# A change to a kernel

A Trainium2 kernel in raw Bass. Each change is traced through the code before it is run; then its result is given, and at the end why.

## The inputs

From the reference program:

~~~python
kernel_name = 'mk_adaln_d2_jaxref_r8_7abfa1'
~~~

The reference program's inputs, by name, type and shape:

~~~text
L0_attn_x: float32 [1, 1024, 256]
L0_attn_Wq: float32 [256, 256]
L0_attn_bq: float32 [256]
L0_attn_Wk: float32 [256, 256]
L0_attn_bk: float32 [256]
L0_attn_Wv: float32 [256, 256]
L0_attn_bv: float32 [256]
L0_attn_Wg: float32 [256, 256]
L0_attn_bg: float32 [256]
L0_attn_Wo: float32 [256, 256]
L0_attn_bo: float32 [256]
L0_ffn_gate_W_packed: int32 [2048, 128]
L0_ffn_gate_scales: float32 [2048, 8]
L0_ffn_up_W_packed: int32 [2048, 128]
L0_ffn_up_scales: float32 [2048, 8]
L0_ffn_down_W_packed: int32 [256, 1024]
L0_ffn_down_scales: float32 [256, 64]
L0_c: float32 [1, 256]
L0_wmod: float32 [256, 1536]
L1_attn_Wq: float32 [256, 256]
L1_attn_bq: float32 [256]
L1_attn_Wk: float32 [256, 256]
L1_attn_bk: float32 [256]
L1_attn_Wv: float32 [256, 256]
L1_attn_bv: float32 [256]
L1_attn_Wo: float32 [256, 256]
L1_attn_bo: float32 [256]
L1_ffn_ln1_w: float32 [256]
L1_ffn_ln2_w: float32 [256]
L1_ffn_Wq: float32 [256, 256]
L1_ffn_Wk: float32 [256, 256]
L1_ffn_Wv: float32 [256, 256]
L1_ffn_Wo: float32 [256, 256]
L1_ffn_A: float32 [256, 16]
L1_ffn_B: float32 [16, 1024]
L1_ffn_W_in_base: float32 [1024, 256]
L1_ffn_W_up_base: float32 [1024, 256]
L1_ffn_W_down: float32 [256, 1024]
L1_c: float32 [1, 256]
L1_wmod: float32 [256, 1536]
~~~

## The kernel

This version passes the check below. Parts that the changes do not touch are left out, as marked.

~~~python
from contextlib import ExitStack
import numpy as np
import concourse.bass as bass
from concourse import mybir
ALU = mybir.AluOpType
ACT = mybir.ActivationFunctionType
AX = mybir.AxisListType.X
F32 = mybir.dt.float32
F32R = mybir.dt.float32r
BF16 = mybir.dt.bfloat16
I32 = mybir.dt.int32
U16 = mybir.dt.uint16
P = 128
T = 1024
D = 256
H = 16
DH = D // H
NT = T // P
KC = D // P
HALF = 512
NH = T // HALF
CHUNK = 64
F0, F1 = 2048, 1024
FC = (F0 // P, F1 // P)
FC_BASE = (0, F0 // P)
R = 16
VW = P + 8
PARTS_ROWS = 96
NEG = -1.0e30
BLOCKS = [(0, 0), (0, 1), (1, 0), (1, 1), (2, 0), (2, 1), (3, 1), (3, 0)]
GROUPS = H // 4
def p1_banks():
    banks = []
    for blk, (g, c) in enumerate(BLOCKS):
        for ch in range(c + 1):
            for qt in range(4 * c, 4 * c + 4):
                w = min(HALF, (qt + 1) * P - ch * HALF)
                k = HALF // w
                for h0 in range(0, 4, k):
                    banks.append((blk, g, c, qt, ch, w, h0, k))
    return banks
BANKS = p1_banks()
BANKS_END = [max(i for i, x in enumerate(BANKS) if x[0] == blk) + 1 for blk in range(len(BLOCKS))]
STEPS = [(blk, g, c, kt) for blk, (g, c) in enumerate(BLOCKS) for kt in range(4 * c + 4)]
STEPS_END = [max(i for i, x in enumerate(STEPS) if x[0] == blk) + 1 for blk in range(len(BLOCKS))]
FULL = [blk for blk, (g, c) in enumerate(BLOCKS) if c == 1]
SPARE = len(STEPS) - 12
def p2_cols(c, kt):
    q0 = max(kt * P, c * HALF)
    return q0, (c + 1) * HALF - q0
def is_diag(c, kt):
    return kt // 4 == c
WT_BANK = (6, 7, 6, 7, 6, 6, 7, 0, 1, 6, 7, 0)
KV_BANK = (2, 3, 6)
RING = 3
def attention_order():
# ... lines 57 to 62 left out
    loaded = [None] * len(BLOCKS)
# ... lines 64 to 67 left out
    def in_ring(what, i, cost):
        nonlocal used, pe
        b = used % RING
        pe = max(pe, freed[b]) + cost
        order.append((what, i, b, holder[b]))
        holder[b] = (what, i)
        used += 1
        return b
    def ready_score():
        if scores == 2 * len(STEPS):
            return None
        i, half = divmod(scores, 2)
        blk = STEPS[i][0]
        if loaded[blk] is None:
            return None
        t = max(pair_free[half], loaded[blk])
        if i >= 2:
            if values < i - 1:
                return None
            t = max(t, value_end[i - 2])
        return t
    def ready_value():
        if values == len(STEPS) or (values, 1) not in ex:
            return None
        blk, _, c, kt = STEPS[values]
        return max(ex[(values, 1)] + hop, copied if kt == 0 else 0.0)
    while values < len(STEPS) or maxima or outs:
        choice = []
        ring = freed[used % RING]
        if maxima:
            choice.append((max(maxima[0][0], ring), 0, "rowmax"))
        if outs:
            choice.append((max(outs[0][0], ring), 1, "out"))
        if banks < len(BANKS):
            choice.append((ring, 2, "max"))
        t = ready_value()
        if t is not None:
            choice.append((t, 3, "value"))
        t = ready_score()
        if t is not None:
            choice.append((t, 4, "score"))
        now = [x for x in choice if x[0] <= pe]
        t, _, what = min(now, key=lambda x: x[1]) if now else min(choice)
        pe = max(pe, t)
        if what == "max":
            blk, g, c, qt, ch, w, h0, k = BANKS[banks]
            b = in_ring("max", banks, k * (w / 2.4 + 14 + 58 * (ch == qt // 4)))
            dve = max(dve, pe + hop) + 157 + 1.04 * k * w
            freed[b] = dve + hop
            banks += 1
            if banks == BANKS_END[blk]:
                if c == 1:
                    dve += 250
                maxima.append((dve + 1700, blk))
        elif what == "rowmax":
            blk = maxima.pop(0)[1]
            b = in_ring("rowmax", blk, 80)
            act = max(act, pe + hop) + 255
            freed[b] = act + hop
            loaded[blk] = act + 3300
        elif what == "out":
            blk = outs.pop(0)[1]
# ... lines 130 to 155 left out
ORDER = attention_order()
def build(nc, a, out):
    ctx = ExitStack()
    with ctx:
        def sb(name, shape, dt=F32):
            return ctx.enter_context(nc.sbuf_tensor(name, shape, dt))
        def sem(name):
            return ctx.enter_context(nc.semaphore(name))
        def overlay(*groups):
            made, most, size = [], 0, {F32: 4, F32R: 4, I32: 4, BF16: 2, U16: 2}
            for group in groups:
                with ExitStack() as e:
                    made.append([e.enter_context(nc.sbuf_tensor(*x)) for x in group])
                most = max(most, sum(int(np.prod(x[1][1:])) * size[x[2]] for x in group))
            sb("hold_" + groups[0][0][0], [P, most // 4], F32)
            return made
# ... lines 172 to 203 left out
        part_sets = [[parts[:, 0], parts[:, 1], other[:, 0], other[:, 1]] for other in (parts2, parts3)]
# ... lines 205 to 247 left out
        psum = ctx.enter_context(nc.psum_tensor("psum", [P, 8, HALF], F32))
        bank = [psum[:, i, :] for i in range(8)]
        scr = nc.dram_tensor("parts_scratch", [4, P, 3, T], BF16, kind="Internal").ap()
        names = """ld_x ld_vec ld_wmod0 ld_wmod0b ld_raw0 ld_bias ld_rope ld_packed ld_scales ld_wmod1
            ld_raw1 ld_raw2 ld_a ld_b
            idz ident_ok const_ok vp_ones kr_ones a_rep_ok b_zero
            silu_c mod_mm mod_cp mod_1 mod_2 mod_ok vec_t vec_ok s4 nib_ok
            wt_t wt_hi wt_lo
            ln_stats ln_mv ln_ve ln_sd ln_rs ln_xn ln_t ln_f ln_hi ln_hl
            pj vj qk_b v_b g_b rp_t1 rp_t2 rp_add el_ex el_f sg
            q_t q_e kv kmd cu oc cd cr ca att_w
            att_t at_e wo_m ysem bt x_upd
            qt sp_h sp_r sp_m sp_l pw qr_ld0 qr_ld1 qr_ld2 qr_ld3 vp_e
            p1_s p1_mx m_max m_step m_t m_c m_ld0 m_ld1 s2 ex pv ob ot at_r
            u_t ss_ok ss_ve ss_sd ss_rs dg rb_m rb_ok a_f a_hi_s woa_m woa_ok ab
            z_m z_ok ha_m mm_f mm_h mm_ok bst h_f h_hi_s h_ok fs
            dq w_sc wf_t wf_h wf_l g_m u_m gl_s it_s it_h it_l fdn out_done""".split()
        names += [f"nat{i}" for i in range(FC[1])]
        S = {n: sem(n) for n in names}
        block = ctx.enter_context(nc.Block())
        @block.sync
        def _(sp):
            def load(dst, src, s):
                sp.dma_start(dst, src).then_inc(S[s], 16)
            xin = a["L0_attn_x"].rearrange("o (t p) d -> p (o t) d", p=P)
            load(x[:, 0:4, :], xin[:, 0:4, :], "ld_x")
# ... lines 274 to 304 left out
            load(a_nat[:, :, :], a["L1_ffn_A"].rearrange("(o p) r -> p o r", p=P), "ld_a")
            sp.wait_ge(S["b_zero"], 1)
            for i in range(3):
                load(b_raw[32 * i:32 * i + R, :], a["L1_ffn_B"], "ld_b")
            sp.wait_ge(S["mod_mm"], 2)
            load(wmod1[:, :, :], a["L1_wmod"].rearrange("(c p) n -> p c n", p=P), "ld_wmod1")
            sp.wait_ge(S["wt_t"], 9)
            for i, n in enumerate("qkvo"):
                load(raw[:, i], a[f"L1_ffn_W{n}"].rearrange("(o p) k -> p o k", p=P), "ld_raw2")
            def parts_out(l, dt):
                for is_k in range(2):
                    w2 = 2 * dt + is_k
                    sp.wait_ge(S["sp_l"], 2 * (4 * l + w2 + 1))
                    sp.dma_start(scr[w2], part_sets[l][w2][:, :, :]).then_inc(S["pw"], 16)
            def spread(l, gp):
                dt, four = divmod(gp, 2)
                if four == 0:
                    sp.wait_ge(S["pw"], 16 * (4 * l + 2 * dt + 2))
                for is_k, (dst, order) in enumerate([(qr, (0, 1, 0, 1, 0, 2)), (kr, (1, 1, 2, 2, 0, 1))]):
                    for slot, part in enumerate(order):
                        sp.dma_start(dst[DH * slot:DH * (slot + 1), 4 * gp:4 * gp + 4, :],
                                     scr[2 * dt + is_k, 4 * DH * four:4 * DH * (four + 1), part, :].rearrange(
                                         "(h d) t -> d h t", d=DH)).then_inc(S[f"qr_ld{gp}"], 16)
            def row_max(l, blk):
                n = len(BLOCKS) * l + blk
                g, c = BLOCKS[blk]
                sp.wait_ge(S["m_c"], n + 1)
                for j in range(4):
                    sp.dma_start(qr[PARTS_ROWS:PARTS_ROWS + 3, 4 * g + j, c * HALF:(c + 1) * HALF],
                                 m3T[12 * j:12 * j + 12, n % 2, :]).then_inc(S[f"m_ld{n % 2}"], 16)
            for l in range(2):
                parts_out(l, 0)
                spread(l, 0)
                spread(l, 1)
                parts_out(l, 1)
                row_max(l, 0)
                spread(l, 2)
                row_max(l, 1)
                spread(l, 3)
                for blk in range(2, len(BLOCKS)):
                    row_max(l, blk)
            sp.wait_ge(S["s2"], 2 * 2 * len(STEPS))
            sp.wait_ge(S["p1_s"], 2 * len(BANKS))
            for f in range(FC[1]):
                for m, n in enumerate(["W_in_base", "W_up_base"]):
                    load(nat[:, m * F0 + f * D:m * F0 + (f + 1) * D],
# ... lines 351 to 354 left out
            for v in range(4):
                sp.wait_ge(S["x_upd"], 12 + v + 1)
                sp.dma_start(xout[:, 2 * v:2 * v + 2, :], x[:, 2 * v:2 * v + 2, :]).then_inc(S["out_done"], 16)
            sp.wait_ge(S["out_done"], 64)
        @block.tensor
        def _(pe):
            def mm3(dst, st_hi, st_lo, mv_hi, mv_lo, first, last):
                pe.matmul(dst, st_hi, mv_hi, start=first, stop=False)
                pe.matmul(dst, st_hi, mv_lo, start=False, stop=False)
                return pe.matmul(dst, st_lo, mv_hi, start=False, stop=last)
            def weight(i, src, split_before=0):
                b = bank[WT_BANK[i]]
                if split_before:
                    pe.wait_ge(S["wt_lo"], split_before)
                for kc in range(KC):
                    for o in range(KC):
                        m = pe.transpose(b[:, kc * D + o * P:kc * D + (o + 1) * P],
                                         src[:, o, kc * P:(kc + 1) * P], ident[:, :])
                m.then_inc(S["wt_t"], 1)
            def layer_norm(n):
                for u in range(4):
                    half, dt = divmod(u, 2)
                    pe.wait_ge(S["ln_xn"], 8 * n + 4 * half + 4)
                    if n == 1 and u == 3:
                        pe.wait_ge(S["mod_cp"], 4)
                    for j in range(4):
                        m = pe.transpose(bank[u][:, j * P:(j + 1) * P],
                                         xn[:, 4 * half + j, dt * P:(dt + 1) * P], ident[:, :])
                    m.then_inc(S["ln_t"], 1)
            def token_major(t, dst, c0, c1):
                for kc in range(KC):
                    m = mm3(dst, h_hi[:, kc, t * P:(t + 1) * P], h_lo[:, kc, t * P:(t + 1) * P],
                            w_hi[:, kc, c0:c1], w_lo[:, kc, c0:c1], kc == 0, kc == KC - 1)
                return m
            def attention_transposes(k):
                for u in range(4):
                    half, dt = divmod(u, 2)
                    pe.wait_ge(S["att_w"], 8 * k + (4 * half + 4 if k == 0 else 8))
                    for j in range(4):
                        m = pe.transpose(bank[(6, 7, 0, 1)[u]][:, j * P:(j + 1) * P],
                                         att[:, 4 * half + j, dt * P:(dt + 1) * P], ident[:, :])
                    m.then_inc(S["att_t"], 1)
            def out_projection(k):
                for u in range(4):
                    half, dt = divmod(u, 2)
                    pe.wait_ge(S["at_e"], 4 * k + 2 * half + 2)
                    for kc in range(KC):
                        m = pe.matmul(bank[2 + u][:, :], woT[k][:, kc, dt * P:(dt + 1) * P],
                                      attT[k][:, kc, half * HALF:(half + 1) * HALF],
                                      start=kc == 0, stop=kc == KC - 1)
                    m.then_inc(S["wo_m"], 1)
            def update(r):
                for v in range(4):
                    pe.wait_ge(S["ysem"], 4 * r + 2 * (v // 2) + 2)
                    if v >= 2:
                        pe.wait_ge(S["x_upd"], 4 * r + v - 1)
                    for j in range(2):
                        for dt in range(KC):
                            m = pe.transpose(bank[6 + v % 2][:, j * D + dt * P:j * D + (dt + 1) * P],
                                             y[:, dt, (2 * v + j) * P:(2 * v + j + 1) * P], ident[:, :])
                    m.then_inc(S["bt"], 1)
# ... lines 416 to 433 left out
            def mlp_in(f, n):
                i, half = divmod(n, 2)
                N = 2 * FC_BASE[f] + n
# ... lines 437 to 459 left out
            def mlp_down(f, n):
                i, half = divmod(n, 2)
                N = 2 * FC_BASE[f] + n
                b = i % 2
                pe.wait_ge(S["it_l"], N + 1)
                for dt in range(KC):
                    w = slice(4 * P + dt * P, 4 * P + (dt + 1) * P)
                    m = mm3(bank[2 * half + dt][:, :], wf_hi[:, b, w], wf_lo[:, b, w],
                            it_hi[:, N % 2, :], it_lo[:, N % 2, :], i == 0, i == FC[f] - 1)
                m.then_inc(S["fdn"], 1)
            def mlp(f):
                units = 2 * FC[f]
                for n in range(units + 1):
                    if n < units:
                        mlp_in(f, n)
                    if n >= 1:
                        mlp_down(f, n - 1)
                    if n % 2 == 0 and n // 2 + 1 < FC[f]:
                        mlp_weights(f, n // 2 + 1)
# ... lines 479 to 481 left out
            def modulation(wmod, l, b, j):
                for kc in range(KC):
                    m = pe.matmul(bank[b][:, j:j + 1], wmod[:, kc, j * P:(j + 1) * P], silc[:, l, kc:kc + 1],
                                  start=kc == 0, stop=kc == KC - 1)
                return m
# ... lines 487 to 511 left out
            def q_transpose(t):
                pe.wait_ge(S["el_f"], t + 1)
                if t >= 2:
                    pe.wait_ge(S["q_e"], t - 1)
                elif t == 0:
                    pe.wait_ge(S["ln_f"], 4)
                for dt in range(KC):
                    m = pe.transpose(bank[t % 2][:, dt * P:(dt + 1) * P], qk[:, t, dt * P:(dt + 1) * P], ident[:, :])
                m.then_inc(S["q_t"], 1)
            def kv_chunk(c):
                t, r = divmod(c, 2)
                rows = slice(CHUNK * r, CHUNK * (r + 1))
                pe.wait_ge(S["el_f"], t + 1)
                if c == 3:
                    pe.wait_ge(S["cu"], 1)
                elif c > 3:
                    pe.wait_ge(S["kmd"], c - 3)
                for f in range(2):
                    m = pe.matmul(bank[KV_BANK[c % 3]][:, f * VW:(f + 1) * VW],
                                  qk[rows, t, D + f * P:D + (f + 1) * P], v1[rows, t, f, :], start=True, stop=True)
                m.then_inc(S["kv"], 1)
            def out_chunk(c):
                t, r = divmod(c, 2)
                rows = slice(CHUNK * r, CHUNK * (r + 1))
                pe.wait_ge(S["cu"], c + 1)
                pe.wait_ge(S["q_e"], t + 1)
                if r == 0 and t >= 2:
                    pe.wait_ge(S["ca"], t - 1)
                for f in range(2):
                    m = pe.matmul(bank[4 + t % 2][rows, f * VW:(f + 1) * VW],
                                  qT[:, f, c * CHUNK:(c + 1) * CHUNK], cum[:, c % 4, f, :], start=True, stop=True)
                m.then_inc(S["oc"], 1)
# ... lines 544 to 590 left out
            for t in range(NT):
                pe.wait_ge(S["ln_hl"], 8 + 2 * (t // 4) + 2)
                if t >= 2:
                    pe.wait_ge(S["qk_b"], 8 + t - 1)
                    pe.wait_ge(S["vp_e"], t - 1)
                token_major(t, bank[4 + 2 * (t % 2)][:, :], 0, 512).then_inc(S["pj"], 1)
                token_major(t, bank[5 + 2 * (t % 2)][:, 0:D], 512, 768).then_inc(S["vj"], 1)
            pe.wait_ge(S["ln_f"], 12)
            for w in range(8):
                dt, is_k, half = w // 4, (w // 2) % 2, w % 2
                pe.wait_ge(S["rp_add"], 8 + 4 * half + 4)
                if w >= 4:
                    pe.wait_ge(S["sp_r"], w - 3)
                for j in range(4):
                    c0 = is_k * D + dt * P
                    m = pe.transpose(bank[w % 4][:, j * P:(j + 1) * P], qk[:, 4 * half + j, c0:c0 + P], ident[:, :])
                m.then_inc(S["qt"], 1)
            def attention(l):
                pe.wait_ge(S["sp_r"], 8 * l + 8)
                pe.wait_ge(S["vp_e"], 8 * l + 8)
                pe.wait_ge(S["kr_ones"], 1)
                pe.wait_ge(S["const_ok"], 1)
                def bank_free(before):
                    if before is None:
                        return
                    what, i = before
                    if what == "max":
                        pe.wait_ge(S["p1_mx"], len(BANKS) * l + i + 1)
                    elif what == "rowmax":
                        pe.wait_ge(S["m_c"], len(BLOCKS) * l + i + 1)
                    else:
                        pe.wait_ge(S["att_w"], 8 * (l + 1) + i + 1)
                groups = []
                for what, i, *at in ORDER:
                    if what == "max":
                        blk, g, c, qt, ch, w, h0, k = BANKS[i]
                        if g not in groups:
                            groups.append(g)
                            pe.wait_ge(S[f"qr_ld{g}"], 16 * 12 * (l + 1))
                        bank_free(at[1])
                        diag = ch == qt // 4
                        for j in range(k):
                            h = 4 * g + h0 + j
                            b = bank[at[0]][:, j * w:(j + 1) * w]
                            m = pe.matmul(b, qr[0:PARTS_ROWS, h, qt * P:(qt + 1) * P],
                                          kr[0:PARTS_ROWS, h, ch * HALF:ch * HALF + w], start=True, stop=not diag)
                            if diag:
                                m = pe.matmul(b[:, w - P:w], identb[:, :], tri[:, :], start=False, stop=True)
                        m.then_inc(S["p1_s"], 1)
                    elif what == "rowmax":
                        n = len(BLOCKS) * l + i
                        pe.wait_ge(S["m_step"], 4 * n + 4)
                        bank_free(at[1])
                        pe.transpose(bank[at[0]][:, :].bitcast(BF16)[0:48, 0:P],
                                     m3[:, n % 2, :, :, :].rearrange("p a b c -> p (a b c)"), identb[:, :]
                                     ).then_inc(S["m_t"], 1)
                    elif what == "score":
                        blk, gp, c, kt = STEPS[i]
                        n = 2 * (len(STEPS) * l + i) + at[0]
                        q0, w = p2_cols(c, kt)
# ... lines 651 to 675 left out
                    elif what == "out":
# ... lines 677 to 681 left out
                        m.then_inc(S["ot"], 1)
                pe.wait_ge(S["p1_mx"], len(BANKS) * (l + 1))
            attention(0)
            attention_transposes(1)
# ... lines 686 to 710 left out
                m.then_inc(S["u_t"], 1)
            for half in range(2):
                pe.wait_ge(S["dg"], 4 * half + 4)
                pe.matmul(bank[4 + half][:, :], ones[:, :], t1[:, half, :], start=True, stop=True
                          ).then_inc(S["rb_m"], 1)
            for w in range(8):
                dt, is_k, half = w // 4, (w // 2) % 2, w % 2
                pe.wait_ge(S["ln_hl"], 12 + 2 * half + 2)
                if w >= 4:
                    pe.wait_ge(S["sp_r"], 8 + w - 3)
                tok = slice(half * HALF, (half + 1) * HALF)
                for kc in range(KC):
                    c0 = is_k * D + dt * P
                    m = mm3(bank[w % 4][:, :], w_hi[:, kc, c0:c0 + P], w_lo[:, kc, c0:c0 + P],
                            h_hi[:, kc, tok], h_lo[:, kc, tok], kc == 0, kc == KC - 1)
                m.then_inc(S["qt"], 1)
            pe.wait_ge(S["rb_ok"], 2)
            for t in range(NT):
                if t >= 2:
                    pe.wait_ge(S["vp_e"], 8 + t - 1)
                token_major(t, bank[5 + 2 * (t % 2)][:, 0:D], 512, 768).then_inc(S["vj"], 1)
            attention(1)
# ... lines 733 to 754 left out
        def _(act):
            def weight_hi(i, dst, off):
                act.wait_ge(S["wt_t"], i + 1)
                act.copy(dst[:, :, off:off + D], bank[WT_BANK[i]][:, :].rearrange("p (c k) -> p c k", c=KC)
                         ).then_inc(S["wt_hi"], 1)
            def layer_norm_std(n):
                act.wait_ge(S["ln_ve"], n + 1)
                act.activation(sd[:, :], ve[:, :], ACT.Sqrt).then_inc(S["ln_sd"], 1)
            def layer_norm_mod(n):
                l, second = divmod(n, 2)
                act.wait_ge(S["mod_ok"], (1, 2, 3, 3)[n])
                for u in range(4):
                    half, dt = divmod(u, 2)
                    act.wait_ge(S["ln_t"], 4 * n + u + 1)
                    act.activation(hT[:, dt, half * HALF:(half + 1) * HALF], bank[u][:, :], ACT.Identity,
                                   scale=onep[:, l, 6 * second + 2 + dt:6 * second + 3 + dt],
                                   bias=mod[:, l, 6 * second + dt:6 * second + dt + 1]).then_inc(S["ln_f"], 1)
            def attention_out(k):
                for u in range(4):
                    half, dt = divmod(u, 2)
                    act.wait_ge(S["att_t"], 4 * k + u + 1)
                    b, dst = bank[(6, 7, 0, 1)[u]], attT[k][:, dt, half * HALF:(half + 1) * HALF]
                    if k == 1:
                        q = act.activation(dst, b[:, :], ACT.Identity, bias=vec[:, 3, dt:dt + 1])
                    else:
                        q = act.copy(dst, b[:, :])
                    q.then_inc(S["at_e"], 1)
            def projected(k):
                act.wait_ge(S["mod_ok"], k + 2)
                for u in range(4):
                    half, dt = divmod(u, 2)
                    act.wait_ge(S["wo_m"], 4 * k + u + 1)
                    act.activation(y[:, dt, half * HALF:(half + 1) * HALF], bank[2 + u][:, :], ACT.Identity,
                                   scale=gate[:, k, 4 + dt:5 + dt], bias=gbo[:, k, dt:dt + 1]).then_inc(S["ysem"], 1)
            def v_copy(l):
                for t in range(NT):
                    act.wait_ge(S["vj"], 8 * (l + 1) + t + 1)
                    if l == 0 and t == 0:
                        act.wait_ge(S["vp_ones"], 1)
                    act.copy(vp[:, t, :, 0:DH], bank[5 + 2 * (t % 2)][:, 0:D].rearrange("p (h d) -> p h d", h=H)
                             ).then_inc(S["vp_e"], 1)
            def split(l):
                def middle(w):
                    act.wait_ge(S["sp_r"], 8 * l + w + 1)
                    n, half = divmod(w, 2)
                    act.copy(part_sets[l][n][:, (1, 2)[n % 2], half * HALF:(half + 1) * HALF], rest[:, w % 2, :]
                             ).then_inc(S["sp_m"], 1)
                for w in range(9):
                    if w < 8:
                        n, half = divmod(w, 2)
                        act.wait_ge(S["qt"], 8 * l + w + 1)
                        if l == 1:
                            act.wait_ge(S["pw"], 16 * (n + 1))
                        act.copy(part_sets[l][n][:, (0, 1)[n % 2], half * HALF:(half + 1) * HALF], bank[w % 4][:, :]
                                 ).then_inc(S["sp_h"], 1)
                    if w >= 1:
                        middle(w - 1)
            def mlp_operand_hi(u):
                half, dt = divmod(u, 2)
                act.wait_ge(S["h_f"], u + 1)
                act.copy(h_hi[:, dt, half * HALF:(half + 1) * HALF], t2[:, u % 2, :]).then_inc(S["h_hi_s"], 1)
            def attention(l):
                for what, i, *at in ORDER:
                    if what == "score":
                        blk, gp, c, kt = STEPS[i]
                        n = 2 * (len(STEPS) * l + i) + at[0]
                        w = p2_cols(c, kt)[1]
                        if i == 0 and at[0] == 0:
                            act.wait_ge(S["pw"], 16 * (4 * l + 4))
                        act.wait_ge(S["s2"], n + 1)
                        if n >= 4:
                            act.wait_ge(S["pv"], n - 3)
                        b = 4 + 2 * at[0]
                        act.activation(pt[:, n % 4, :, 0:w], psum[:, b:b + 2, 0:w], ACT.Exp, scale=0.25
                                       ).then_inc(S["ex"], 1)
                        if l == 1 and at[0] == 1 and i - SPARE in (1, 3, 5, 7):
                            mlp_operand_hi((i - SPARE) // 2)
                    elif what == "rowmax":
                        n = len(BLOCKS) * l + i
                        act.wait_ge(S["m_t"], n + 1)
                        if n >= 2:
# ... lines 836 to 838 left out
                    elif what == "copy":
                        n = 8 * l + i
                        act.wait_ge(S["pv"], 2 * (len(STEPS) * l + STEPS_END[i]))
                        if n >= 2:
                            act.wait_ge(S["ot"], n - 1)
                        act.copy(osb[:, n % 2, :], bank[3][:, :]).then_inc(S["ob"], 1)
            def mlp_weights_hi(f, i):
                n = FC_BASE[f] + i
                if n >= 2:
                    act.wait_ge(S["fdn"], 2 * (n - 1))
                for k, (b, c0, c1) in enumerate([(6, 0, 512), (7, 512, 768)]):
                    act.wait_ge(S["wf_t"], 2 * n + k + 1)
                    act.copy(wf_hi[:, i % 2, c0:c1], bank[b][:, 0:c1 - c0]).then_inc(S["wf_h"], 1)
            def mlp(f, func):
                units = 2 * FC[f]
                for n in range(units + 1):
                    N = 2 * FC_BASE[f] + n
# ... lines 856 to 943 left out
        def _(ve_):
            dve = ve_
            def weight_lo(i, n, off):
                dve.wait_ge(S["wt_hi"], i + 1)
                dve.tensor_tensor(w_lo[:, :, off:off + D], bank[WT_BANK[i]][:, :].rearrange("p (c k) -> p c k", c=KC),
                                  w_hi[:, :, off:off + D].bitcast(F32), ALU.subtract).then_inc(S["wt_lo"], 1)
            def layer_norm_stats(n, t0):
                for t in range(t0, t0 + 2):
                    if n == 0:
                        dve.wait_ge(S["ld_x"], 32)
                    else:
                        dve.wait_ge(S["x_upd"], 4 * (n - 1) + t // 2 + 1)
                    dve.bn_stats(stats[:, t, :], x[:, t, :]).then_inc(S["ln_stats"], 1)
                for t in range(max(t0 - 2, 0), NT if t0 == NT - 2 else t0):
                    dve.wait_ge(S["ln_stats"], 8 * n + t + 1)
                    dve.bn_aggr(mv[:, t, :], stats[:, t, :]).then_inc(S["ln_mv"], 1)
            def layer_norm(n):
                dve.wait_ge(S["ln_mv"], 8 * n + 8)
                dve.tensor_scalar(ve[:, :], mv[:, :, 1], 1e-5, None, ALU.add).then_inc(S["ln_ve"], 1)
                dve.wait_ge(S["ln_sd"], n + 1)
                dve.reciprocal(rs[:, :], sd[:, :]).then_inc(S["ln_rs"], 1)
                dve.wait_ge(S["ln_rs"], n + 1)
                for t in range(NT):
                    dve.tensor_scalar(xn[:, t, :], x[:, t, :], mv[:, t, 0:1], rs[:, t:t + 1],
                                      ALU.subtract, ALU.mult).then_inc(S["ln_xn"], 1)
            def halves(n):
                for u in range(5):
                    if u < 4:
                        half, dt = divmod(u, 2)
                        dve.wait_ge(S["ln_f"], 4 * n + u + 1)
                        tok = slice(half * HALF, (half + 1) * HALF)
                        dve.tensor_copy(h_hi[:, dt, tok], hT[:, dt, tok]).then_inc(S["ln_hi"], 1)
                    if u >= 1:
                        half, dt = divmod(u - 1, 2)
# ... lines 978 to 981 left out
            def modulation_copy(i, l, b, c0, c1):
                dve.wait_ge(S["mod_mm"], i + 1)
                dve.tensor_copy(mod[:, l, c0:c1], bank[b][:, c0:c1]).then_inc(S["mod_cp"], 1)
            def modulation_first():
                modulation_copy(0, 0, 5, 0, 4)
                dve.wait_ge(S["mod_cp"], 1)
                dve.tensor_scalar(onep[:, 0, 0:4], mod[:, 0, 0:4], 1.0, None, ALU.add).then_inc(S["mod_ok"], 1)
# ... lines 989 to 1005 left out
            def pairs(ap, l, i):
                if l == 0:
                    return ap.rearrange("p (h j two) -> p h j two", h=2 * H, two=2)[:, :, :, i]
                return ap.rearrange("p (h two j) -> p h two j", h=2 * H, two=2)[:, :, i, :]
            def rope_cos(l, t):
                dve.wait_ge(S["qk_b"], 8 * l + t + 1)
                if t >= 2:
                    dve.wait_ge(S["el_f" if l == 0 else "rp_add"], t - 1 if l == 0 else 8 + t - 1)
                dve.tensor_tensor(t1[:, t % 2, :].rearrange("p (h d) -> p h d", d=DH),
                                  qk[:, t, :].rearrange("p (h d) -> p h d", d=DH),
                                  rope_c[:, l, t, :].unsqueeze(1).to_broadcast([P, 2 * H, DH]), ALU.mult
                                  ).then_inc(S["rp_t1"], 1)
            def rope_add(l, t):
                dve.wait_ge(S["rp_t1"], 8 * l + t + 1)
                dve.wait_ge(S["rp_t2"], 8 * l + t + 1)
                dve.scalar_tensor_tensor(qk[:, t, :], t1[:, t % 2, :], 1.0 - l, t2[:, t % 2, :], ALU.add, ALU.add
                                         ).then_inc(S["rp_add"], 1)
            def update(r):
                dve.wait_ge(S["ln_xn"], 8 * (r + 1))
                for v in range(4):
                    dve.wait_ge(S["bt"], 4 * r + v + 1)
                    dve.tensor_tensor(x[:, 2 * v:2 * v + 2, :], bank[6 + v % 2][:, :].rearrange("p (t d) -> p t d", t=2),
                                      x[:, 2 * v:2 * v + 2, :], ALU.add).then_inc(S["x_upd"], 1)
                    if r < 3 and v >= 1:
                        layer_norm_stats(r + 1, 2 * v - 2)
                if r < 3:
                    layer_norm_stats(r + 1, 6)
            def split(l):
                for w in range(9):
                    if w < 8:
                        n, half = divmod(w, 2)
                        dve.wait_ge(S["sp_h"], 8 * l + w + 1)
                        if w >= 2:
                            dve.wait_ge(S["sp_l"], 8 * l + w - 1)
                        dve.tensor_tensor(rest[:, w % 2, :], bank[w % 4][:, :],
                                          part_sets[l][n][:, (0, 1)[n % 2], half * HALF:(half + 1) * HALF], ALU.subtract
                                          ).then_inc(S["sp_r"], 1)
                    if w >= 1:
                        n, half = divmod(w - 1, 2)
                        tok = slice(half * HALF, (half + 1) * HALF)
                        dve.wait_ge(S["sp_m"], 8 * l + w)
                        dve.tensor_tensor(part_sets[l][n][:, (2, 0)[n % 2], tok], rest[:, (w - 1) % 2, :],
                                          part_sets[l][n][:, (1, 2)[n % 2], tok], ALU.subtract).then_inc(S["sp_l"], 1)
            def scaled_product(u, w, f_sem, ok_sem, ok_base):
                half, dt = divmod(u, 2)
                tok = slice(half * HALF, (half + 1) * HALF)
                dve.wait_ge(S["rb_ok"], half + 1)
                if u >= 2:
                    dve.wait_ge(S[ok_sem], ok_base + u - 1)
                dve.scalar_tensor_tensor(t2[:, u % 2, :], hT[:, dt, tok], vec[:, w, dt:dt + 1], rb[:, tok],
                                         ALU.mult, ALU.mult).then_inc(S[f_sem], 1)
            def scaled_low(u, hi_sem, ok_sem):
                half, dt = divmod(u, 2)
                tok = slice(half * HALF, (half + 1) * HALF)
                dve.wait_ge(S[hi_sem], u + 1)
                dve.tensor_tensor(h_lo[:, dt, tok], t2[:, u % 2, :], h_hi[:, dt, tok].bitcast(F32),
                                  ALU.subtract).then_inc(S[ok_sem], 1)
            def low_rank_halves():
                dve.wait_ge(S["a_rep_ok"], 2)
                dve.tensor_copy(a_hi[:, :, :], a_rep[:, :, :]).then_inc(S["ab"], 1)
                dve.wait_ge(S["ab"], 1)
                dve.tensor_tensor(a_lo[:, :, :], a_rep[:, :, :], a_hi[:, :, :].bitcast(F32), ALU.subtract
                                  ).then_inc(S["ab"], 1)
                dve.wait_ge(S["ld_b"], 48)
                dve.wait_ge(S["pw"], 16 * 8)
                dve.tensor_copy(b_hi[0:96, :], b_raw[0:96, :]).then_inc(S["bst"], 1)
                dve.wait_ge(S["bst"], 1)
                dve.tensor_tensor(b_hi[32:64, :], b_raw[32:64, :], b_hi[32:64, :].bitcast(F32), ALU.subtract
                                  ).then_inc(S["bst"], 1)
            def mlp_operands(k):
                if k == 0:
                    dve.wait_ge(S["vj"], 24)
                    low_rank_halves()
                elif k <= 8 and k % 2 == 1:
                    scaled_product(k // 2, 6, "h_f", "h_ok", 0)
                elif k <= 8:
                    scaled_low(k // 2 - 1, "h_hi_s", "h_ok")
            def attention(l):
                for what, i, *at in ORDER:
                    if what == "max":
                        n = len(BANKS) * l + i
                        blk, g, c, qt, ch, w, h0, k = BANKS[i]
                        nb = len(BLOCKS) * l + blk
                        dve.wait_ge(S["p1_s"], n + 1)
                        if i == (BANKS_END[blk - 1] if blk else 0) and nb >= 2:
# ... lines 1091 to 1100 left out
                    elif what == "out":
# ... lines 1102 to 1106 left out
                        b = bank[at[0]][:, :].rearrange("p (t h d) -> p t h d", t=4, h=4)
                        dve.reciprocal(rd[:, :, :], b[:, :, :, DH]).then_inc(S["at_r"], 1)
                        dve.wait_ge(S["at_r"], n + 1)
                        dve.tensor_tensor(att[:, 4 * c:4 * c + 4, 4 * gp * DH:4 * (gp + 1) * DH].rearrange(
                            "p t (h d) -> p t h d", h=4), b[:, :, :, 0:DH],
                            rd[:, :, :].unsqueeze(3).to_broadcast([P, 4, 4, DH]), ALU.mult).then_inc(S["att_w"], 1)
            def dequantise_bits(i):
                g2 = packed[:, 0:2 * F0].bitcast(U16).rearrange("p (m f k two) -> p m f k two", m=2, f=FC[0], two=2)
# ... lines 1115 to 1128 left out
            def dequantise_value(i):
                dve.wait_ge(S["dq"], 5 * i + 2)
                dve.tensor_scalar(nib[:, :, :], nib[:, :, :], 0x3E00, None, ALU.bitwise_or).then_inc(S["dq"], 1)
                dve.wait_ge(S["dq"], 5 * i + 3)
                dve.tensor_scalar(dbl[:, :, :], nib[:, :, :].bitcast(BF16), 2.0, -0.25, ALU.mult, ALU.add
                                  ).then_inc(S["dq"], 1)
                dve.wait_ge(S["dq"], 5 * i + 4)
                dve.tensor_tensor(dbl[:, :, :], dbl[:, :, :], nib[:, :, :].bitcast(BF16), ALU.min
                                  ).then_inc(S["dq"], 1)
                dve.wait_ge(S["dq"], 5 * i + 5)
                dve.tensor_tensor(nib[:, :, :], dbl[:, :, :].bitcast(U16), sgn[:, :, :], ALU.bitwise_or
                                  ).then_inc(S["nib_ok"], 1)
            def mlp_weights_lo(f, i):
                n = FC_BASE[f] + i
                if n >= 2:
                    dve.wait_ge(S["fdn"], 2 * (n - 1))
                for k, (b, c0, c1) in enumerate([(6, 0, 512), (7, 512, 768)]):
                    dve.wait_ge(S["wf_h"], 2 * n + k + 1)
                    dve.tensor_tensor(wf_lo[:, i % 2, c0:c1], bank[b][:, 0:c1 - c0],
                                      wf_hi[:, i % 2, c0:c1].bitcast(F32), ALU.subtract).then_inc(S["wf_l"], 1)
            def mlp(f):
                units = 2 * FC[f]
                for n in range(units):
                    N = 2 * FC_BASE[f] + n
# ... lines 1153 to 1172 left out
            def elu_add(t):
                dve.wait_ge(S["el_ex"], t + 1)
                dve.scalar_tensor_tensor(qk[:, t, :], t1[:, t % 2, :], 1.0, qk[:, t, :], ALU.min, ALU.max
                                         ).then_inc(S["el_f"], 1)
# ... lines 1177 to 1192 left out
            def denominators(t):
                dve.wait_ge(S["oc"], 2 * t + 2)
                if t:
                    dve.wait_ge(S["cr"], t)
                b = bank[4 + t % 2][:, 0:2 * VW].rearrange("p (f e) -> p f e", f=2)
                dve.tensor_scalar(rc[:, 0, :, :], b[:, :, P:VW], 1e-6, None, ALU.add).then_inc(S["cd"], 1)
            def reciprocals(t):
                dve.wait_ge(S["cd"], t + 1)
                if t:
                    dve.wait_ge(S["ca"], t)
                dve.reciprocal(rc[:, 1, :, :], rc[:, 0, :, :]).then_inc(S["cr"], 1)
            def normalise(t):
                dve.wait_ge(S["cr"], t + 1)
                b = bank[4 + t % 2][:, 0:2 * VW].rearrange("p (f e) -> p f e", f=2)
                dve.tensor_tensor(att[:, t, :].rearrange("p (f h d) -> p f h d", f=2, h=8),
                                  b[:, :, 0:P].rearrange("p f (h d) -> p f h d", h=8),
                                  rc[:, 1, :, :].unsqueeze(3).to_broadcast([P, 2, 8, DH]), ALU.mult
                                  ).then_inc(S["ca"], 1)
# ... lines 1211 to 1289 left out
            for half in range(2):
# ... lines 1291 to 1295 left out
                tok = slice(half * HALF, (half + 1) * HALF)
                dve.tensor_copy(m_hi[0:96, tok], t2[0:96, half, :]).then_inc(S["mm_h"], 1)
                dve.wait_ge(S["mm_h"], half + 1)
                dve.tensor_tensor(m_hi[64:96, tok], t2[64:96, half, :], m_hi[64:96, tok].bitcast(F32), ALU.subtract
                                  ).then_inc(S["mm_ok"], 1)
            mlp(1)
            for u in range(4):
                half, dt = divmod(u, 2)
                dve.wait_ge(S["fdn"], 2 * (FC[0] + FC[1]) - 1 + half)
                tok = slice(half * HALF, (half + 1) * HALF)
                dve.tensor_tensor(hT[:, dt, tok], bank[u][:, :], hT[:, dt, tok], ALU.add).then_inc(S["fs"], 1)
            update(3)
        @block.gpsimd
        def _(pool):
# ... lines 1310 to 1319 left out
            pool.affine_select(out=blocks, in_=blocks, compare_op=ALU.is_ge, fill=0.0, base=0,
                               pattern=[[-DH, 8], [0, DH]], channel_multiplier=1).then_inc(S["idz"], 1)
            pool.affine_select(out=bd[:, P:VW], in_=bd[:, P:VW], compare_op=ALU.is_ge, fill=0.0, base=0,
                               pattern=[[-DH, 8]], channel_multiplier=1).then_inc(S["idz"], 1)
            pool.affine_select(out=tri[:, :], in_=tri[:, :], compare_op=ALU.is_ge, fill=NEG, base=0,
                               pattern=[[-1, P]], channel_multiplier=1).then_inc(S["idz"], 1)
# ... lines 1326 to 1328 left out
            pool.affine_select(out=bd[:, P:VW], in_=bd[:, P:VW], compare_op=ALU.is_ge, fill=0.0, base=DH - 1,
                               pattern=[[DH, 8]], channel_multiplier=-1).then_inc(S["const_ok"], 1)
            pool.memset(b_raw[0:96, :], 0.0).then_inc(S["b_zero"], 1)
            pool.memset(a_rep[:, :, :], 0.0).then_inc(S["a_rep_ok"], 1)
# ... lines 1333 to 1358 left out
            def mlp(f):
                def scale(i):
                    pool.wait_ge(S["nib_ok"], i + 1)
                    if i >= 2:
                        pool.wait_ge(S["wf_t"], 2 * (i - 1))
                    for m in range(3):
                        src = nib[:, :, m * P:(m + 1) * P].bitcast(BF16).rearrange("p n (b j) -> p b j n", b=8)
                        q = pool.tensor_tensor(
                            wd[:, i % 2, m * D:(m + 1) * D].rearrange("p (b j n) -> p b j n", b=8, n=2), src,
                            scales[:, m, i, :].unsqueeze(2).unsqueeze(3).to_broadcast([P, 8, 16, 2]), ALU.mult)
                    q.then_inc(S["w_sc"], 1)
# ... lines 1370 to 1375 left out
                for n in range(2 * FC[f]):
                    N = 2 * FC_BASE[f] + n
# ... lines 1378 to 1392 left out
            def attention(l):
                for blk, (g, c) in enumerate(BLOCKS):
                    n = len(BLOCKS) * l + blk
                    b = n % 2
                    if c:
                        pool.wait_ge(S["m_max"], len(FULL) * l + FULL.index(blk) + 1)
                    else:
                        pool.wait_ge(S["p1_mx"], len(BANKS) * l + BANKS_END[blk])
                    if n >= 2:
                        pool.wait_ge(S["m_t"], n - 1)
# ... lines 1403 to 1414 left out
def rope_tables():
    f = np.float32
    cos, sin = np.zeros((2, T, DH), f), np.zeros((2, T, DH), f)
    inv = (f(1.0) / np.power(f(10000.0), np.arange(0, DH, 2, dtype=f) / f(DH))).astype(f)
    ang = np.arange(T, dtype=f)[:, None] * inv[None, :]
    cos[0, :, 0::2] = cos[0, :, 1::2] = np.cos(ang)
    sin[0, :, 0::2], sin[0, :, 1::2] = -np.sin(ang), np.sin(ang)
    theta = np.power(f(10000.0), f(-2.0) * np.arange(DH // 2, dtype=f) / f(DH)).astype(f)
    ang = np.arange(1, T + 1, dtype=f)[:, None] * theta[None, :]
    cos[1, :, :8] = cos[1, :, 8:] = np.cos(ang)
    sin[1, :, :8], sin[1, :, 8:] = -np.sin(ang), np.sin(ang)
    return cos, sin
_INS = ["L0_attn_x", "L0_attn_Wq", "L0_attn_bq", "L0_attn_Wk", "L0_attn_bk", "L0_attn_Wv", "L0_attn_bv", "L0_attn_Wg",
# ... lines 1428 to 1432 left out
def kernel(**inputs):
# ... lines 1434 to 1441 left out
    for name, arr in [*given.items(), ("rope_cos", cos), ("rope_sin", sin)]:
        arrays[f"in_{name}"] = arr
        args[name] = nc.dram_tensor(f"in_{name}", arr.shape, _mybir.dt.from_np(arr.dtype), kind="ExternalInput").ap()
    out = nc.dram_tensor("out_0", (1, T, D), _mybir.dt.float32, kind="ExternalOutput").ap()
# ... lines 1446 to 1449 left out
~~~

## The check

Each version is built for the chip and then run in the instruction-level simulator with its race detector on. The run must end, and the outputs must be finite and agree with the reference within bounds. A version can fail by a data race, a semaphore race, a deadlock, NaN or inf, wrong values, a read of memory that it has not written, or a refusal by the build. The simulator fills memory that was never written with NaN and refuses most reads of bytes that still belong to an earlier tile. The race detector takes semaphore waits and drains, with what follows from them, as order. Queue order serves between TensorE's matmuls and transposes, except in the row-tile case below; on another engine it does not order a compute instruction's write after an earlier compute instruction's read, whatever the distance. It also counts as data races, when nothing orders them, two engines on one PSUM bank and 32-partition quadrant, reads included; two matmuls from different row tiles of one tiling mode into one bank and quadrant; and two Pool instructions in which different Q7 cores both read or both write the same 16 partitions, the cores being counted from each operand's start partition. A wait on an engine's compute instruction covers its earlier compute instructions. Most reads of SBUF or PSUM bytes last written under another tensor's name are refused, padding included.

## Change 1, to the kernel above

~~~diff
--- before.py
+++ after.py
@@ -27,8 +27,8 @@
 VW = P + 8
 PARTS_ROWS = 96
 NEG = -1.0e30
-BLOCKS = [(0, 0), (0, 1), (1, 0), (1, 1), (2, 0), (2, 1), (3, 1), (3, 0)]
 GROUPS = H // 4
+BLOCKS = [(g, c) for c in range(NH) for g in range(GROUPS)]
 def p1_banks():
     banks = []
     for blk, (g, c) in enumerate(BLOCKS):
@@ -102,10 +102,10 @@
             choice.append((ring, 2, "max"))
         t = ready_value()
         if t is not None:
-            choice.append((t, 3, "value"))
+            choice.append((t, 4, "value"))
         t = ready_score()
         if t is not None:
-            choice.append((t, 4, "score"))
+            choice.append((t, 3, "score"))
         now = [x for x in choice if x[0] <= pe]
         t, _, what = min(now, key=lambda x: x[1]) if now else min(choice)
         pe = max(pe, t)
@@ -257,7 +257,7 @@
             pj vj qk_b v_b g_b rp_t1 rp_t2 rp_add el_ex el_f sg
             q_t q_e kv kmd cu oc cd cr ca att_w
             att_t at_e wo_m ysem bt x_upd
-            qt sp_h sp_r sp_m sp_l pw qr_ld0 qr_ld1 qr_ld2 qr_ld3 vp_e
+            qt sp_h sp_r sp_m sp_l pw0 pw1 qr_ld0 qr_ld1 qr_ld2 qr_ld3 vp_e
             p1_s p1_mx m_max m_step m_t m_c m_ld0 m_ld1 s2 ex pv ob ot at_r
             u_t ss_ok ss_ve ss_sd ss_rs dg rb_m rb_ok a_f a_hi_s woa_m woa_ok ab
             z_m z_ok ha_m mm_f mm_h mm_ok bst h_f h_hi_s h_ok fs
@@ -311,20 +311,20 @@
             sp.wait_ge(S["wt_t"], 9)
             for i, n in enumerate("qkvo"):
                 load(raw[:, i], a[f"L1_ffn_W{n}"].rearrange("(o p) k -> p o k", p=P), "ld_raw2")
-            def parts_out(l, dt):
+            def parts_out(l, half, dt):
                 for is_k in range(2):
                     w2 = 2 * dt + is_k
-                    sp.wait_ge(S["sp_l"], 2 * (4 * l + w2 + 1))
-                    sp.dma_start(scr[w2], part_sets[l][w2][:, :, :]).then_inc(S["pw"], 16)
-            def spread(l, gp):
-                dt, four = divmod(gp, 2)
-                if four == 0:
-                    sp.wait_ge(S["pw"], 16 * (4 * l + 2 * dt + 2))
+                    tok = slice(half * HALF, (half + 1) * HALF)
+                    sp.wait_ge(S["sp_l"], 8 * l + 4 * half + w2 + 1)
+                    sp.dma_start(scr[w2, :, :, tok], part_sets[l][w2][:, :, tok]).then_inc(S[f"pw{dt}"], 16)
+            def spread(l, half, dt):
+                tok = slice(half * HALF, (half + 1) * HALF)
+                sp.wait_ge(S[f"pw{dt}"], 16 * (4 * l + 2 * half + 2))
                 for is_k, (dst, order) in enumerate([(qr, (0, 1, 0, 1, 0, 2)), (kr, (1, 1, 2, 2, 0, 1))]):
                     for slot, part in enumerate(order):
-                        sp.dma_start(dst[DH * slot:DH * (slot + 1), 4 * gp:4 * gp + 4, :],
-                                     scr[2 * dt + is_k, 4 * DH * four:4 * DH * (four + 1), part, :].rearrange(
-                                         "(h d) t -> d h t", d=DH)).then_inc(S[f"qr_ld{gp}"], 16)
+                        sp.dma_start(dst[slot:PARTS_ROWS:6, 8 * dt:8 * dt + 8, tok],
+                                     scr[2 * dt + is_k, :, part, tok].rearrange("(h d) t -> d h t", d=DH)
+                                     ).then_inc(S[f"qr_ld{2 * half + dt}"], 16)
             def row_max(l, blk):
                 n = len(BLOCKS) * l + blk
                 g, c = BLOCKS[blk]
@@ -333,15 +333,18 @@
                     sp.dma_start(qr[PARTS_ROWS:PARTS_ROWS + 3, 4 * g + j, c * HALF:(c + 1) * HALF],
                                  m3T[12 * j:12 * j + 12, n % 2, :]).then_inc(S[f"m_ld{n % 2}"], 16)
             for l in range(2):
-                parts_out(l, 0)
-                spread(l, 0)
-                spread(l, 1)
-                parts_out(l, 1)
+                parts_out(l, 0, 0)
+                spread(l, 0, 0)
+                parts_out(l, 0, 1)
+                spread(l, 0, 1)
+                parts_out(l, 1, 0)
+                parts_out(l, 1, 1)
                 row_max(l, 0)
-                spread(l, 2)
+                spread(l, 1, 0)
                 row_max(l, 1)
-                spread(l, 3)
-                for blk in range(2, len(BLOCKS)):
+                row_max(l, 2)
+                spread(l, 1, 1)
+                for blk in range(3, len(BLOCKS)):
                     row_max(l, blk)
             sp.wait_ge(S["s2"], 2 * 2 * len(STEPS))
             sp.wait_ge(S["p1_s"], 2 * len(BANKS))
@@ -597,7 +600,7 @@
                 token_major(t, bank[5 + 2 * (t % 2)][:, 0:D], 512, 768).then_inc(S["vj"], 1)
             pe.wait_ge(S["ln_f"], 12)
             for w in range(8):
-                dt, is_k, half = w // 4, (w // 2) % 2, w % 2
+                half, dt, is_k = w // 4, (w // 2) % 2, w % 2
                 pe.wait_ge(S["rp_add"], 8 + 4 * half + 4)
                 if w >= 4:
                     pe.wait_ge(S["sp_r"], w - 3)
@@ -620,13 +623,13 @@
                         pe.wait_ge(S["m_c"], len(BLOCKS) * l + i + 1)
                     else:
                         pe.wait_ge(S["att_w"], 8 * (l + 1) + i + 1)
-                groups = []
+                loaded = []
                 for what, i, *at in ORDER:
                     if what == "max":
                         blk, g, c, qt, ch, w, h0, k = BANKS[i]
-                        if g not in groups:
-                            groups.append(g)
-                            pe.wait_ge(S[f"qr_ld{g}"], 16 * 12 * (l + 1))
+                        if (g // 2, c) not in loaded:
+                            loaded.append((g // 2, c))
+                            pe.wait_ge(S[f"qr_ld{2 * c + g // 2}"], 16 * 12 * (l + 1))
                         bank_free(at[1])
                         diag = ch == qt // 4
                         for j in range(k):
@@ -714,7 +717,7 @@
                 pe.matmul(bank[4 + half][:, :], ones[:, :], t1[:, half, :], start=True, stop=True
                           ).then_inc(S["rb_m"], 1)
             for w in range(8):
-                dt, is_k, half = w // 4, (w // 2) % 2, w % 2
+                half, dt, is_k = w // 4, (w // 2) % 2, w % 2
                 pe.wait_ge(S["ln_hl"], 12 + 2 * half + 2)
                 if w >= 4:
                     pe.wait_ge(S["sp_r"], 8 + w - 3)
@@ -796,15 +799,16 @@
             def split(l):
                 def middle(w):
                     act.wait_ge(S["sp_r"], 8 * l + w + 1)
-                    n, half = divmod(w, 2)
+                    half, n = divmod(w, 4)
                     act.copy(part_sets[l][n][:, (1, 2)[n % 2], half * HALF:(half + 1) * HALF], rest[:, w % 2, :]
                              ).then_inc(S["sp_m"], 1)
                 for w in range(9):
                     if w < 8:
-                        n, half = divmod(w, 2)
+                        half, n = divmod(w, 4)
                         act.wait_ge(S["qt"], 8 * l + w + 1)
-                        if l == 1:
-                            act.wait_ge(S["pw"], 16 * (n + 1))
+                        if l == 1 and w == 0:
+                            for dt in range(2):
+                                act.wait_ge(S[f"pw{dt}"], 16 * 4)
                         act.copy(part_sets[l][n][:, (0, 1)[n % 2], half * HALF:(half + 1) * HALF], bank[w % 4][:, :]
                                  ).then_inc(S["sp_h"], 1)
                     if w >= 1:
@@ -820,7 +824,8 @@
                         n = 2 * (len(STEPS) * l + i) + at[0]
                         w = p2_cols(c, kt)[1]
                         if i == 0 and at[0] == 0:
-                            act.wait_ge(S["pw"], 16 * (4 * l + 4))
+                            for dt in range(2):
+                                act.wait_ge(S[f"pw{dt}"], 16 * (4 * l + 4))
                         act.wait_ge(S["s2"], n + 1)
                         if n >= 4:
                             act.wait_ge(S["pv"], n - 3)
@@ -1033,7 +1038,7 @@
             def split(l):
                 for w in range(9):
                     if w < 8:
-                        n, half = divmod(w, 2)
+                        half, n = divmod(w, 4)
                         dve.wait_ge(S["sp_h"], 8 * l + w + 1)
                         if w >= 2:
                             dve.wait_ge(S["sp_l"], 8 * l + w - 1)
@@ -1041,7 +1046,7 @@
                                           part_sets[l][n][:, (0, 1)[n % 2], half * HALF:(half + 1) * HALF], ALU.subtract
                                           ).then_inc(S["sp_r"], 1)
                     if w >= 1:
-                        n, half = divmod(w - 1, 2)
+                        half, n = divmod(w - 1, 4)
                         tok = slice(half * HALF, (half + 1) * HALF)
                         dve.wait_ge(S["sp_m"], 8 * l + w)
                         dve.tensor_tensor(part_sets[l][n][:, (2, 0)[n % 2], tok], rest[:, (w - 1) % 2, :],
@@ -1067,7 +1072,8 @@
                 dve.tensor_tensor(a_lo[:, :, :], a_rep[:, :, :], a_hi[:, :, :].bitcast(F32), ALU.subtract
                                   ).then_inc(S["ab"], 1)
                 dve.wait_ge(S["ld_b"], 48)
-                dve.wait_ge(S["pw"], 16 * 8)
+                for dt in range(2):
+                    dve.wait_ge(S[f"pw{dt}"], 16 * 8)
                 dve.tensor_copy(b_hi[0:96, :], b_raw[0:96, :]).then_inc(S["bst"], 1)
                 dve.wait_ge(S["bst"], 1)
                 dve.tensor_tensor(b_hi[32:64, :], b_raw[32:64, :], b_hi[32:64, :].bitcast(F32), ALU.subtract
~~~

### Trace

1. Hunks, in order.
- BLOCKS becomes c-major: (0,0),(1,0),(2,0),(3,0),(0,1),(1,1),(2,1),(3,1). BANKS, STEPS, FULL and ORDER follow from it.
- The priorities of "value" and "score" swap in `attention_order`.
- Semaphore `pw` becomes `pw0` and `pw1`.
- `parts_out` and `spread` go by token half and dt. DRAM `scr`, `qr`, `kr` and `qr_ld0..3` are touched, and the destination partitions become `slot:PARTS_ROWS:6`.
- The SP layer loop is reordered.
- The two PE `qt` loops, ACT `split` and DVE `split` decode w as half-major.
- The PE `qr_ld` wait is keyed by (g // 2, c).
- The waits on `pw` in ACT `split`, ACT `attention` and `low_rank_halves` become pairs.

2. Names. `GROUPS` now stands above BLOCKS, and `NH` is defined earlier, so the comprehension resolves. STEPS is 4·4 + 4·8 = 48, so SPARE stays 36. It now falls at kt 4 of block 6 rather than at that block's start. FULL = [4, 5, 6, 7], which the Pool looks up only for c = 1 blocks.

3. Decoding of w. PE uses `half, dt, is_k = w // 4, (w // 2) % 2, w % 2`; ACT and DVE use `half, n = divmod(w, 4)`. Then n = 2·dt + is_k: w=0 is q, dt 0, half 0; w=5 is k, dt 0, half 1 (n=1); w=7 is n=3, half 1. `middle(w)` and DVE's w-1 branch decode the same way. Bank w % 4 and `rest[:, w % 2]` still go by w, so the `sp_r` and `sp_l` guards keep their meaning. The three engines agree.

4. Does `parts_out` read finished bytes? It waits `sp_l >= 8l + 4half + w2 + 1`. For l=0, half 1, w2=3 that is 8; for l=1, half 0, w2=0 it is 9. DVE's increment number 8l+w+1 belongs to half = w//4, n = w%4, an exact match. That DVE instruction itself waited for `sp_m`, and the earlier one for `sp_h`, so all three parts of that token half are complete. ACT writing the other half meanwhile touches other columns.

5. `pw` counts. Each `parts_out` adds 32 to one of the two, 64 per layer on each. `spread(0,0,0)` waits pw0 ≥ 32 with exactly two DMAs issued. `spread(0,1,0)` waits 64 with four. For l=1 the values are 96 and 128. Could a later DMA's early increments fill a wait, as the Trainium skill warns for DMAs that share a semaphore? No more than the awaited DMAs have been issued when SP waits: pw0's second pair is issued after the first wait has passed. Every wait is for the full count.

6. Shapes of `spread`. `slot:96:6` gives 16 partitions (slot 5: 5 to 95). The destination is [16, 8, 512]. The source `scr[w2, :, part, tok]` is [128, 512], rearranged with d=16 to [16, 8, 512]. Head 8dt + h reads rows 16h + d, as before with `four`. The six slots fill rows 0 to 95 without overlap. Partition is now 6d + slot in both `qr` and `kr`, so each product still pairs the same parts; only the summation order changes. Is the partition step of 6 legal? The one-row rule in the Trainium skill's SBUF page concerns compute engines; its DMA page takes the partition from dim 0, where this step sits. Later dims remain in the partition's row. The compute operands stay `qr[0:PARTS_ROWS, ...]`, with a unit step.

7. `qr_ld` counts. Each (half, dt) issues 12 DMAs, 192 per layer. PE waits `qr_ld{2c + g//2}` at 192·(l+1). Does a c=1 bank with ch=0 have the half-0 keys? Blocks 0 to 3 come first, so qr_ld0 (g=0) and qr_ld1 (g=2) were waited before qr_ld2 (block 4) and qr_ld3 (block 6). For c=0 banks, ch=0 and qt<4 read tokens 0 to 511 only, while `spread(l,1,*)` writes 512 to 1023. No overlap.

8. SP order against PE order. SP blocks in `row_max(l,0)` on m_c before `spread(l,1,0)`, which block 4's first max bank needs. Is rowmax 0 earlier in ORDER? A c=0 block has 1+2+4+4 = 11 banks, about 7 µs of modelled DVE time; its rowmax is ready 1.7 µs after the block and has priority 0. So rowmax 0 lands in block 1, and rowmax 2 in block 3. `spread(l,1,1)` needs rowmax 1 and 2, ahead of block 6. ACT's rowmax 2 and later may need an earlier row_max's DMA (those lines are left out); row_max 0 to 2 are issued without needing rowmax 3, so no cycle appears. Row_max 3 follows `spread(l,1,1)`, which only needs pw1.

9. Earlier first write into `qr`/`kr`. It used to follow sp_l 4, which implied rp_add 16; now sp_l 2 implies rp_add 12 through PE. Could bytes overlaid there still be in use by rope of tokens 512 and up? The overlay lines are left out. DVE's `split` was already dependent on all rope_add through w=1 in the old order, so it must stand after them on DVE, and a wait on its instruction covers them and, through `rp_t2`, their Pool partners. The later transposes that read `qk` overlapped `spread` before too.

10. Reuse in layer 1. New `scr` writes follow sp_l 9, hence PE's qt after attention(0), where all four `qr_ld` counts were met; the old reads are done. The same chain covers PE reads of `qr` and `kr`. ACT writes part sets in layer 1 only after pw0 and pw1 ≥ 64, at w == 0 and before any of its copies; DVE follows through `sp_h`. `pt` waits for both at 64(l+1), and `b_hi` for both at 128, all four layer-1 DMAs on each. SP issues those without needing attention's results.

11. Priority swap. `ready_score` still demands `values >= i - 1`, so step i-2's value is in ORDER before score i. ACT's wait pv ≥ n-3 (at most 2i-2) is met by it. Value needs (values, 1) in `ex`. Only preference changes.

12. Spare work. ACT's `mlp_operand_hi` runs at i = 37, 39, 41, 43. DVE's trigger for `mlp_operands` is left out, as are the m_max and score details; nothing printed breaks there. att_w counts go by block position, 8 per layer, and the transposes with k ≥ 1 wait for all 8.

13. Weighing. No printed line shows a fault. The riskiest new access is the half-wise spread into `qr`/`kr` while PE works on the other half; `pe.wait_ge(S[f"qr_ld{2 * c + g // 2}"], 16 * 12 * (l + 1))` with c=0 blocks first closes it. What remains is the left-out attention code under the new block order. The forecast is a pass.

Verdict before the run: it passes the check (chance of passing: 77 in 100).

### Result

The version passed the check.

## Why change 1 passed

A near version failed with a semaphore race:

~~~text
SemaphoreRace: SP (I-147) waits for semaphore $176 pw >= 96, which can be met by SP (I-134) (incremented it to 80), SP (I-136) (incremented it to 96) and also by SP (I-138) (incremented it to 112), SP (I-140) (incremented it to 128): on hardware the wait may pass after either.
~~~

From that version to this one:

~~~diff
--- before.py
+++ after.py
@@ -258,5 +258,5 @@
             q_t q_e kv kmd cu oc cd cr ca att_w
             att_t at_e wo_m ysem bt x_upd
-            qt sp_h sp_r sp_m sp_l pw qr_ld0 qr_ld1 qr_ld2 qr_ld3 vp_e
+            qt sp_h sp_r sp_m sp_l pw0 pw1 qr_ld0 qr_ld1 qr_ld2 qr_ld3 vp_e
             p1_s p1_mx m_max m_step m_t m_c m_ld0 m_ld1 s2 ex pv ob ot at_r
             u_t ss_ok ss_ve ss_sd ss_rs dg rb_m rb_ok a_f a_hi_s woa_m woa_ok ab
@@ -317,8 +317,8 @@
                     tok = slice(half * HALF, (half + 1) * HALF)
                     sp.wait_ge(S["sp_l"], 8 * l + 4 * half + w2 + 1)
-                    sp.dma_start(scr[w2, :, :, tok], part_sets[l][w2][:, :, tok]).then_inc(S["pw"], 16)
+                    sp.dma_start(scr[w2, :, :, tok], part_sets[l][w2][:, :, tok]).then_inc(S[f"pw{dt}"], 16)
             def spread(l, half, dt):
                 tok = slice(half * HALF, (half + 1) * HALF)
-                sp.wait_ge(S["pw"], 16 * (8 * l + 4 * half + 2 * dt + 2))
+                sp.wait_ge(S[f"pw{dt}"], 16 * (4 * l + 2 * half + 2))
                 for is_k, (dst, order) in enumerate([(qr, (0, 1, 0, 1, 0, 2)), (kr, (1, 1, 2, 2, 0, 1))]):
                     for slot, part in enumerate(order):
@@ -808,5 +808,6 @@
                         act.wait_ge(S["qt"], 8 * l + w + 1)
                         if l == 1 and w == 0:
-                            act.wait_ge(S["pw"], 16 * 8)
+                            for dt in range(2):
+                                act.wait_ge(S[f"pw{dt}"], 16 * 4)
                         act.copy(part_sets[l][n][:, (0, 1)[n % 2], half * HALF:(half + 1) * HALF], bank[w % 4][:, :]
                                  ).then_inc(S["sp_h"], 1)
@@ -824,5 +825,6 @@
                         w = p2_cols(c, kt)[1]
                         if i == 0 and at[0] == 0:
-                            act.wait_ge(S["pw"], 16 * (8 * l + 8))
+                            for dt in range(2):
+                                act.wait_ge(S[f"pw{dt}"], 16 * (4 * l + 4))
                         act.wait_ge(S["s2"], n + 1)
                         if n >= 4:
@@ -1071,5 +1073,6 @@
                                   ).then_inc(S["ab"], 1)
                 dve.wait_ge(S["ld_b"], 48)
-                dve.wait_ge(S["pw"], 16 * 16)
+                for dt in range(2):
+                    dve.wait_ge(S[f"pw{dt}"], 16 * 8)
                 dve.tensor_copy(b_hi[0:96, :], b_raw[0:96, :]).then_inc(S["bst"], 1)
                 dve.wait_ge(S["bst"], 1)
~~~

The riskiest place is `spread(l, 1, 0)`. SP issues `parts_out(l, 1, 0)` and `parts_out(l, 1, 1)` back to back, four DMAs, and after `row_max(l, 0)` waits for the first two only.

`.then_inc(S[f"pw{dt}"], 16)` with `sp.wait_ge(S[f"pw{dt}"], 16 * (4 * l + 2 * half + 2))` keeps this right. For l=0, half 1, dt 0 the wait is `pw0` at 64, and exactly four `pw0` DMAs have been issued; the dt 1 pair counts on `pw1`.

The near version had one `pw` and waited for 16·(0 + 4 + 0 + 2) = 96. `spread(0, 0, 1)` had already waited for 64, so the four new DMAs step the count to 80, 96, 112 and 128. These are the message's I-134, I-136, I-138 and I-140, and SP I-147 may pass on the increments of the last two while a dt 0 write to `scr` is still in flight.

The deciding rule is in the message, a wait "which can be met by" other increments, and in the Trainium skill's DMA page: engines finish independently, and two DMAs in flight on one semaphore can fill a count before the first has landed. Stale parts in `qr` or `kr` on a chip are possible for the near version; it was not run on one, and `row_max(l, 0)` stands between these DMAs and the wait.

The trace in hindsight. The forecast was right. Step 5 decided it: it asked whether a later DMA's early increments could fill a wait, and counted issued against awaited DMAs on `pw0`. The waits recount to 32 and 64 in layer 0 and 96 and 128 in layer 1, on `pw0` and `pw1` alike. Step 5 spells out only `pw0`; `pw1` also has no surplus, since its second pair follows `spread(l, 0, 1)`'s wait.

Step 8's fear of a cycle, step 9's overlay question and step 12's spare work rested partly on left-out lines. The pass settles them for the simulator only. It also shows that the build and simulator accept the partition step of 6 in step 6; a chip was not run.

To carry over. When a change issues several DMA groups before waiting for the first of them, count the increments already issued on that semaphore at each wait. If they exceed the awaited value, and the surplus ones are not ordered after the awaited ones, the wait does not name its group; a semaphore of its own for each group, as here, or such an order cures it.
